# A change to a kernel

A Trainium2 kernel in Tile for eight cores. Each change is traced through the code before it is run; then its result is given, and at the end why.

## The inputs

From the reference program:

~~~python
kernel_name = 'mk_adaln_d1_jaxref_r8_cb75fe'
~~~

The reference program's inputs, by name, type and shape, before any split over the cores:

~~~text
L0_attn_hidden_states: bfloat16 [16, 256, 128]
L0_attn_in_proj_w: bfloat16 [128, 512]
L0_attn_conv_w: bfloat16 [256, 4]
L0_attn_conv_b: bfloat16 [256]
L0_attn_x_proj_w: bfloat16 [256, 96]
L0_attn_dt_proj_w: bfloat16 [64, 256]
L0_attn_dt_proj_b: bfloat16 [256]
L0_attn_dt_ln_w: bfloat16 [64]
L0_attn_b_ln_w: bfloat16 [16]
L0_attn_c_ln_w: bfloat16 [16]
L0_attn_A_log: bfloat16 [256, 16]
L0_attn_D_skip: bfloat16 [256]
L0_attn_out_proj_w: bfloat16 [256, 128]
L0_attn_input_ln_w: bfloat16 [128]
L0_attn_pre_moe_ln_w: bfloat16 [128]
L0_attn_gate_w: bfloat16 [128, 512]
L0_attn_up_w: bfloat16 [128, 512]
L0_attn_down_w: bfloat16 [512, 128]
L0_ffn_w1s: bfloat16 [128, 512]
L0_ffn_w2s: bfloat16 [128, 512]
L0_ffn_w3s: bfloat16 [512, 128]
L0_ffn_W1: bfloat16 [8, 128, 512]
L0_ffn_W2: bfloat16 [8, 128, 512]
L0_ffn_W3: bfloat16 [8, 512, 128]
L0_ffn_Wg: bfloat16 [128, 8]
L0_c: bfloat16 [16, 128]
L0_wmod: bfloat16 [128, 768]
~~~

## The kernel

This version passes the check below.

~~~python
import concourse.bass as bass
import concourse.tile as tile
from concourse import mybir
F32 = mybir.dt.float32
F32R = mybir.dt.float32r
F16 = mybir.dt.float16
BF16 = mybir.dt.bfloat16
AF = mybir.ActivationFunctionType
ALU = mybir.AluOpType
NB = 2
T = 256
P = 128
NS = 16
BIG = 1.0e36
LEAD = 8
def input_shard_spec():
    ax = ("core_a", "core_b", "hbm")
    return {
        "L0_attn_hidden_states": (ax, None, None),
        "L0_c": (ax, None),
    }
def kernel(tc, ins, outs):
    nc = tc.nc
    with tc.sbuf_pool(name="const", bufs=1) as cp, \
            tc.sbuf_pool(name="work", bufs=2) as wp, \
            tc.sbuf_pool(name="scan", bufs=3) as sp, \
            tc.psum_pool(name="pm", bufs=2) as pm, \
            tc.psum_pool(name="pd", bufs=2) as pd, \
            tc.psum_pool(name="pb", bufs=2) as pb, \
            tc.psum_pool(name="pacc", bufs=1) as pacc:
        body(tc, nc, ins, outs, cp, wp, sp, pm, pd, pb, pacc)
def body(tc, nc, ins, outs, cp, wp, sp, pm, pd, pb, pacc):
    V, S, G, PE, SY = nc.vector, nc.scalar, nc.gpsimd, nc.tensor, nc.sync
    A = lambda n: ins["L0_attn_" + n]
    Fi = lambda n: ins["L0_ffn_" + n]
    out = outs[0]
    LNEXP = "natural_log_exp_and_others"
    def ctile(shape, dt, name):
        return cp.tile(shape, dt, name=name)
    def mm(shape=None, dt=F32):
        return pm.tile(shape or [P, 512], dt, tag="mm", name="mm")
    col = lambda a: a.rearrange("(p o) -> p o", o=1)
    x_tok = ctile([P, NB, 2 * P], BF16, "x_tok")
    win = ctile([P, 512], BF16, "win")
    vecs = ctile([P, 8], BF16, "vecs")
    cT = ctile([P, NB], BF16, "cT")
    wmod = wp.tile([P, 768], BF16, tag="zt", name="wmod", bufs=1)
    cw = ctile([P, 2, 4], BF16, "cw")
    alog = ctile([P, 2, NS], BF16, "alog")
    xpw = ctile([P, 2, 96], BF16, "xpw")
    dtw0 = ctile([64, 256], BF16, "dtw0")
    brow0 = ctile([1, 256], BF16, "brow0")
    wout0 = ctile([P, 2, P], BF16, "wout0")
    wg0 = ctile([P, 512], BF16, "wg0")
    wu0 = ctile([P, 512], BF16, "wu0")
    wd0 = ctile([P, 4, P], BF16, "wd0")
    wgate0 = ctile([P, 8], BF16, "wgate0")
    W1 = ctile([P, 9 * 512], BF16, "W1")
    W2 = ctile([P, 9 * 512], BF16, "W2")
    W3 = ctile([P, 9 * 512], BF16, "W3")
    V.memset(vecs[:], 0.0)
    SY.dma_start(out=x_tok[:], in_=A("hidden_states")[:, :, :].rearrange("b (p j) h -> p b (j h)", j=2))
    S.dma_start(out=cT[:], in_=ins["L0_c"][:, :].rearrange("b d -> d b"))
    S.preload_act_table_set(LNEXP)
    SY.dma_start(out=wmod[:], in_=ins["L0_wmod"][:, :])
    SY.dma_start(out=win[:], in_=A("in_proj_w")[:, :])
    SY.dma_start(out=cw[:], in_=A("conv_w")[:, :].rearrange("(c p) k -> p c k", p=P))
    SY.dma_start(out=vecs[:, 0:1], in_=col(A("input_ln_w")[:]))
    SY.dma_start(out=alog[:], in_=A("A_log")[:, :].rearrange("(c p) n -> p c n", p=P))
    SY.dma_start(out=vecs[:, 5:7], in_=A("conv_b")[:].rearrange("(c p) -> p c", p=P))
    SY.dma_start(out=xpw[:], in_=A("x_proj_w")[:, :].rearrange("(c p) m -> p c m", p=P))
    SY.dma_start(out=vecs[0:64, 4:5], in_=col(A("dt_ln_w")[:]))
    SY.dma_start(out=vecs[64:80, 4:5], in_=col(A("b_ln_w")[:]))
    SY.dma_start(out=vecs[96:112, 4:5], in_=col(A("c_ln_w")[:]))
    SY.dma_start(out=dtw0[:], in_=A("dt_proj_w")[:, :])
    SY.dma_start(out=brow0[:, :], in_=A("dt_proj_b")[:].rearrange("(o f) -> o f", o=1))
    SY.dma_start(out=vecs[:, 2:4], in_=A("D_skip")[:].rearrange("(c p) -> p c", p=P))
    SY.dma_start(out=wout0[:], in_=A("out_proj_w")[:, :].rearrange("(c p) m -> p c m", p=P))
    SY.dma_start(out=vecs[:, 1:2], in_=col(A("pre_moe_ln_w")[:]))
    SY.dma_start(out=wg0[:], in_=A("gate_w")[:, :])
    SY.dma_start(out=wu0[:], in_=A("up_w")[:, :])
    SY.dma_start(out=wd0[:], in_=A("down_w")[:, :].rearrange("(c p) m -> p c m", p=P))
    SY.dma_start(out=wgate0[:], in_=Fi("Wg")[:, :])
    SY.dma_start(out=W3[:, 4096:4608].rearrange("p (c m) -> p c m", c=4), in_=Fi("w3s")[:, :].rearrange("(c p) m -> p c m", p=P))
    SY.dma_start(out=W1[:, 4096:4608], in_=Fi("w1s")[:, :])
    SY.dma_start(out=W2[:, 4096:4608], in_=Fi("w2s")[:, :])
    SY.dma_start(out=W1[:, 0:4096].rearrange("p (e i) -> p e i", e=8), in_=Fi("W1")[:, :, :].rearrange("e h i -> h e i"))
    SY.dma_start(out=W2[:, 0:4096].rearrange("p (e i) -> p e i", e=8), in_=Fi("W2")[:, :, :].rearrange("e h i -> h e i"))
    SY.dma_start(out=W3[:, 0:4096].rearrange("p (e c m) -> p e c m", e=8, c=4),
                 in_=Fi("W3")[:, :, :].rearrange("e (c p) m -> p e c m", p=P))
    def diag(out_ap, in_ap, n):
        G.affine_select(out=out_ap, in_=in_ap, pattern=[[0, n], [-1, P]], compare_op=ALU.is_equal,
                        fill=0.0, base=0, channel_multiplier=1)
    def rsq(src, eps, name):
        l = wp.tile([P, T], F32, tag="rsl", name=name + "l")
        S.activation(out=l[:], in_=src, func=AF.Ln, bias=eps[:])
        r = wp.tile([P, T], F32, tag="rsr", name=name + "r")
        S.activation(out=r[:], in_=l[:], func=AF.Exp, scale=-0.5)
        return r
    recv = ctile([P, NB, 8, T], BF16, "recv")
    send = ctile([P, NB, T], BF16, "send")
    onesf = ctile([P, P], F32, "onesf")
    identb = ctile([P, P], BF16, "identb")
    cent32 = ctile([P, P], F32, "cent32")
    centb = ctile([P, P], BF16, "centb")
    epsln = ctile([P, 1], F32, "epsln")
    epsr = ctile([P, 1], F32, "epsr")
    meanr = ctile([P, P], F32R, "meanr")
    wmod32 = wp.tile([P, 768], F32, tag="PT", name="wmod32", bufs=1)
    identh = ctile([P, P], F16, "identh")
    onesr = ctile([P, T], F32R, "onesr")
    vec32 = ctile([P, 8], F32, "vec32")
    lnw, premoe, catw = vec32[:, 0:1], vec32[:, 1:2], vec32[:, 4:5]
    mod = ctile([P, 6, NB], F32, "mod")
    Wk = ctile([P, 4, 256], F32R, "Wk")
    Wz = ctile([P, 256], F32R, "Wz")
    xw = ctile([P, 2, P], F32R, "xw")
    blk = ctile([P, P], F32R, "blk")
    dtw = ctile([P, 256], F32R, "dtw")
    brow = ctile([P, 256], F32R, "brow")
    aneg = ctile([P, 2, NS], F32, "aneg")
    dA = ctile([P, 2 * NS, P], F32R, "dA")
    dD = ctile([P, 2, P], F32R, "dD")
    ones16 = ctile([P, P], F16, "ones16")
    sel = ctile([P, NS, P], F16, "sel")
    wout = ctile([P, 2, P], F32R, "wout")
    wg = ctile([P, 512], F32R, "wg")
    wu = ctile([P, 512], F32R, "wu")
    wd = ctile([P, 4, P], F32R, "wd")
    wgate = ctile([P, 8], F32, "wgate")
    identf = ctile([P, P], F32, "identf")
    tri = ctile([P, P], F16, "tri")
    iotaS = ctile([P, 768], F16, "iotaS")
    iota8 = ctile([P, 8], F32, "iota8")
    thr = ctile([P, 3], F32, "thr")
    ce = ctile([P, 8], F32, "ce")
    ones8 = ctile([P, 8], F32, "ones8")
    mhalf = ctile([P, 2], F32, "mhalf")
    sg = ctile([P, NB], F32, "sg")
    ec = ctile([P, NB], F32, "ec")
    sc = ctile([P, NB], F32, "sc")
    wgp = [ctile([P, 8], F32, "wgp%d" % b) for b in range(NB)]
    L0 = [ctile([P, 8], F32, "L0%d" % b) for b in range(NB)]
    hns = [ctile([P, T + 4], F32R, "hn%d" % b) for b in range(NB)]
    st = [dict() for _ in range(NB)]
    def setup_first():
        G.memset(onesf[:], 1.0)
        G.affine_select(out=identb[:], in_=onesf[:], pattern=[[-1, P]], compare_op=ALU.is_equal, fill=0.0,
                        base=0, channel_multiplier=1)
        V.memset(epsln[:], 1e-5)
        V.memset(epsr[:], 1e-6)
        V.memset(meanr[:].bitcast(F32), 1.0 / P)
        V.memset(ones16[:], 1.0)
        for b in range(NB):
            V.memset(hns[b][:, 0:4].bitcast(F32), 0.0)
        V.tensor_scalar(out=cent32[:], in0=identb[:], scalar1=-1.0 / P, scalar2=None, op0=ALU.add)
        V.tensor_copy(out=centb[:], in_=cent32[:])
        G.affine_select(out=sel[:], in_=ones16[:].unsqueeze(1).to_broadcast([P, NS, P]),
                        pattern=[[-1, NS], [0, P]], compare_op=ALU.is_equal, fill=0.0, base=-96,
                        channel_multiplier=1)
    def setup_mod():
        S.activation(out=ec[:], in_=cT[:], func=AF.Exp, scale=-1.0)
        S.activation(out=ec[:], in_=ec[:], func=AF.Ln, bias=1.0)
        S.activation(out=ec[:], in_=ec[:], func=AF.Exp, scale=-1.0)
        V.tensor_tensor(out=sc[:], in0=ec[:], in1=cT[:], op=ALU.mult)
        V.tensor_copy(out=wmod32[:, 0:256], in_=wmod[:, 0:256])
    def mod_part(ks):
        pmod = mm([P, len(ks), NB])
        for i, k in enumerate(ks):
            PE.matmul(pmod[:, i, :], lhsT=wmod32[:, k * P:(k + 1) * P], rhs=sc[:], start=True, stop=True)
        for i, k in enumerate(ks):
            if k in (1, 4):
                V.tensor_scalar(out=mod[:, k, :], in0=pmod[:, i, :], scalar1=1.0, scalar2=None, op0=ALU.add)
            else:
                V.tensor_copy(out=mod[:, k, :], in_=pmod[:, i, :])
    def setup_wk():
        V.tensor_copy(out=vec32[:, 0:1], in_=vecs[:, 0:1])
        for h in range(2):
            if h:
                yield
            pw = pd.tile([P, 2, 256], F32, tag="pd", name="pw")
            for kk in range(2):
                for c in range(2):
                    PE.matmul(pw[:, kk, c * P:(c + 1) * P],
                              lhsT=cw[:, c, h * 2 + kk:h * 2 + kk + 1].to_broadcast([P, P]),
                              rhs=identb[:], start=True, stop=True)
            for kk in range(2):
                V.scalar_tensor_tensor(out=Wk[:, h * 2 + kk, :], in0=pw[:, kk, :], scalar=lnw, in1=win[:, 0:256],
                                       op0=ALU.mult, op1=ALU.mult)
        V.tensor_scalar(out=Wz[:], in0=win[:, 256:512], scalar1=lnw, scalar2=None, op0=ALU.mult)
    def setup_an():
        S.activation(out=aneg[:], in_=alog[:], func=AF.Exp)
        V.tensor_scalar(out=aneg[:], in0=aneg[:], scalar1=-1.0, scalar2=None, op0=ALU.mult)
        an2 = aneg[:].rearrange("p c n -> p (c n)")
        for i in range(0, 32, 8):
            diag(dA[:, i:i + 8, :], an2[:, i:i + 8].unsqueeze(2).to_broadcast([P, 8, P]), 8)
    def setup_b():
        V.memset(xw[:].bitcast(F32), 0.0)
        V.memset(dtw[:].bitcast(F32), 0.0)
        V.memset(brow[:].bitcast(F32), 0.0)
        V.memset(onesr[:].bitcast(F32), 1.0)
        V.memset(blk[:].bitcast(F32), 0.0)
        V.memset(blk[0:64, 0:64].bitcast(F32), 1.0 / 64)
        V.memset(blk[64:80, 64:80].bitcast(F32), 1.0 / 16)
        V.memset(blk[96:112, 96:112].bitcast(F32), 1.0 / 16)
        V.tensor_copy(out=vec32[:, 5:7], in_=vecs[:, 5:7])
        V.tensor_copy(out=vec32[:, 4:5], in_=vecs[:, 4:5])
        V.tensor_copy(out=xw[:, :, 0:80], in_=xpw[:, :, 0:80])
        V.tensor_copy(out=xw[:, :, 96:112], in_=xpw[:, :, 80:96])
        V.tensor_copy(out=dtw[0:64, :], in_=dtw0[:])
        V.tensor_copy(out=brow[0:1, :], in_=brow0[:])
        V.tensor_copy(out=identh[:], in_=identb[:])
    def setup_late():
        V.tensor_copy(out=vec32[:, 1:4], in_=vecs[:, 1:4])
        diag(dD[:], vec32[:, 2:4].unsqueeze(2).to_broadcast([P, 2, P]), 2)
        V.tensor_copy(out=wout[:], in_=wout0[:])
        V.tensor_scalar(out=wg[:], in0=wg0[:], scalar1=premoe, scalar2=None, op0=ALU.mult)
        V.tensor_scalar(out=wu[:], in0=wu0[:], scalar1=premoe, scalar2=None, op0=ALU.mult)
        V.tensor_copy(out=wd[:], in_=wd0[:])
        V.tensor_copy(out=wgate[:], in_=wgate0[:])
        V.memset(ones8[:], 1.0)
        V.memset(mhalf[:], -0.5)
        yield
        mod_part((2, 3, 4, 5))
        yield
        for k in (2, 5):
            V.tensor_scalar(out=sg[:], in0=mod[:, k, :], scalar1=0.0, scalar2=2.0, op0=ALU.is_ge, op1=ALU.mult)
            V.scalar_tensor_tensor(out=mod[:, k, :], in0=mod[:, k, :], scalar=-1.0, in1=mod[:, k, :], op0=ALU.mult, op1=ALU.max)
            V.tensor_scalar(out=mod[:, k, :], in0=mod[:, k, :], scalar1=0.25, scalar2=None, op0=ALU.max)
            V.scalar_tensor_tensor(out=mod[:, k, :], in0=sg[:], scalar=-1.0, in1=mod[:, k, :], op0=ALU.add, op1=ALU.mult)
        yield
        gws = []
        for b in range(NB):
            gw = wp.tile([P, 8], F32, tag="gw", name="gw")
            V.tensor_scalar(out=gw[:], in0=wgate[:], scalar1=mod[:, 4, b:b + 1], scalar2=None, op0=ALU.mult)
            gws.append(gw)
        pw = mm([P, 2, 2, 8])
        for b in range(NB):
            PE.matmul(pw[:, b, 0, :], lhsT=cent32[:], rhs=gws[b][:], start=True, stop=True)
            PE.matmul(pw[:, b, 1, :], lhsT=mod[:, 3, b:b + 1].to_broadcast([P, P]), rhs=wgate[:], start=True, stop=True)
        yield
        for b in range(NB):
            V.tensor_copy(out=wgp[b][:], in_=pw[:, b, 0, :])
            V.tensor_copy(out=L0[b][:], in_=pw[:, b, 1, :])
        yield
    def setup_pool():
        G.affine_select(out=identf[:], in_=onesf[:], pattern=[[-1, P]], compare_op=ALU.is_equal, fill=0.0,
                        base=0, channel_multiplier=1)
        G.affine_select(out=tri[:], in_=ones16[:], pattern=[[1, P]], compare_op=ALU.is_gt, fill=0.0,
                        base=0, channel_multiplier=-1)
        G.iota(iotaS[:], pattern=[[1, 768]], base=0, channel_multiplier=0, allow_small_or_imprecise_dtypes=True)
        G.iota(iota8[:], pattern=[[1, 8]], base=0, channel_multiplier=0, allow_small_or_imprecise_dtypes=True)
        G.iota(thr[:], pattern=[[64, 3]], base=64, channel_multiplier=0, allow_small_or_imprecise_dtypes=True)
        G.iota(ce[:], pattern=[[-64, 8]], base=448, channel_multiplier=0, allow_small_or_imprecise_dtypes=True)
        G.tensor_copy(out=wmod32[:, 256:768], in_=wmod[:, 256:768])
    def pre_a(b):
        d = st[b]
        pt = mm([P, T])
        for j in range(2):
            PE.matmul(pt[:, j::2], lhsT=x_tok[:, b, j * P:(j + 1) * P], rhs=identb[:], start=True, stop=True)
        xT = ctile([P, T], BF16, "xT%d" % b)
        S.copy(out=xT[:], in_=pt[:])
        yield
        pxc = (pb if b else pacc).tile([P, T], F32, tag="pb" if b else "F0", name="pxc")
        PE.matmul(pxc[:], lhsT=centb[:], rhs=xT[:], start=True, stop=True)
        sq = wp.tile([P, T], F32R, tag="sq", name="sq")
        S.activation(out=sq[:], in_=pxc[:], func=AF.Square)
        yield
        pv = mm([P, T])
        PE.matmul(pv[:], lhsT=meanr[:], rhs=sq[:], start=True, stop=True)
        r = rsq(pv[:], epsln, "ln1")
        yield
        h0 = wp.tile([P, T], F32, tag="h0", name="h0")
        V.scalar_tensor_tensor(out=h0[:], in0=pxc[:], scalar=mod[:, 1, b:b + 1], in1=r[:], op0=ALU.mult, op1=ALU.mult)
        sq2 = wp.tile([P, T], F32R, tag="sq", name="sq2")
        S.activation(out=sq2[:], in_=h0[:], func=AF.Square, bias=mod[:, 0, b:b + 1])
        hT = ctile([P, T], F32, "hT%d" % b)
        G.tensor_scalar(out=hT[:], in0=h0[:], scalar1=mod[:, 0, b:b + 1], scalar2=None, op0=ALU.add)
        yield
        pv2 = mm([P, T])
        PE.matmul(pv2[:], lhsT=meanr[:], rhs=sq2[:], start=True, stop=True)
        r2 = rsq(pv2[:], epsr, "rms1")
        yield
        hn = hns[b]
        V.scalar_tensor_tensor(out=hn[:, 4:T + 4], in0=h0[:], scalar=mod[:, 0, b:b + 1], in1=r2[:], op0=ALU.add, op1=ALU.mult)
        d.update(xT=xT, hT=hT, hn=hn)
        yield
    def in_proj(b):
        d = st[b]
        pxs = pd.tile([P, 2, T], F32, tag="pd", name="pxs")
        for c in range(2):
            for k in range(4):
                PE.matmul(pxs[:, c, :], lhsT=Wk[:, k, c * P:(c + 1) * P], rhs=d["hn"][:, k + 1:k + 1 + T],
                          start=(k == 0), stop=(k == 3))
        d["pxs"] = pxs
    def x_silu(b):
        d = st[b]
        xs = ctile([P, 2, T], F32R, "xs%d" % b)
        for c in range(2):
            S.activation(out=xs[:, c, :], in_=d["pxs"][:, c, :], func=AF.Silu, bias=vec32[:, 5 + c:6 + c])
        d["xs"] = xs
    def z_proj(b):
        pz = pb.tile([P, 2, T], F32, tag="pb", name="pz")
        for c in range(2):
            PE.matmul(pz[:, c, :], lhsT=Wz[:, c * P:(c + 1) * P], rhs=st[b]["hn"][:, 4:T + 4], start=True, stop=True)
        st[b]["pz"] = pz
    def z_silu(b):
        zs = ctile([P, 2, T], F32, "zs%d" % b)
        S.activation(out=zs[:], in_=st[b]["pz"][:], func=AF.Silu)
        st[b]["zs"] = zs
    def x_proj(b):
        d = st[b]
        pp = pacc.tile([P, T], F32, tag="yp" if b else "F0", name="pp")
        for c in range(2):
            PE.matmul(pp[:], lhsT=xw[:, c, :], rhs=d["xs"][:, c, :], start=(c == 0), stop=(c == 1))
        sq3 = wp.tile([P, T], F32R, tag="sq", name="sq3")
        S.activation(out=sq3[:], in_=pp[:], func=AF.Square)
        d.update(pp=pp, sq3=sq3)
    def pre_c(b):
        d = st[b]
        xs, pp, sq3 = d["xs"], d["pp"], d["sq3"]
        pv3 = mm([P, T])
        PE.matmul(pv3[:], lhsT=blk[:], rhs=sq3[:], start=True, stop=True)
        r3 = rsq(pv3[:], epsr, "rms2")
        yield
        pn = wp.tile([P, T], F32R, tag="pn", name="pn", bufs=1)
        V.scalar_tensor_tensor(out=pn[:], in0=pp[:], scalar=catw, in1=r3[:], op0=ALU.mult, op1=ALU.mult)
        pnh = ctile([P, T], F16, "pnh%d" % b)
        V.tensor_copy(out=pnh[:], in_=pn[:])
        pdt = mm([P, 2, T])
        for c in range(2):
            PE.matmul(pdt[:, c, :], lhsT=dtw[:, c * P:(c + 1) * P], rhs=pn[:], start=True, stop=False)
            PE.matmul(pdt[:, c, :], lhsT=brow[:, c * P:(c + 1) * P], rhs=onesr[:], start=False, stop=True)
        pbt = pm.tile([P, 2, P], F16, tag="mm", name="pbt")
        for j in range(2):
            PE.transpose(pbt[:, j, :], pnh[:, j * P:(j + 1) * P], identh[:])
        sgd = wp.tile([P, 2, T], F32, tag="sgd", name="sgd", bufs=1)
        for c in range(2):
            S.activation(out=sgd[:, c, :], in_=pdt[:, c, :], func=AF.Abs)
            S.activation(out=sgd[:, c, :], in_=sgd[:, c, :], func=AF.Exp, scale=-1.0)
            S.activation(out=sgd[:, c, :], in_=sgd[:, c, :], func=AF.Ln, bias=1.0)
        yield
        BT = wp.tile([P, 2, NS], F16, tag="BT", name="BT")
        V.tensor_copy(out=BT[:], in_=pbt[:, :, 64:80])
        d["BT"], d["dB"] = BT, {}
        dt = ctile([P, 2, T], F32R, "dt%d" % b)
        u = wp.tile([P, 2, T], F16, tag="u", name="u", bufs=1)
        uT = ctile([P, 2, 2, P], F16, "uT%d" % b)
        d.update(dt=dt, uT=uT, pnh=pnh, a={}, Cb={})
        if b == 0:
            build_dB(b, 0)
            build_dB(b, 1)
        for c in range(2):
            V.scalar_tensor_tensor(out=dt[:, c, :], in0=pdt[:, c, :], scalar=0.0, in1=sgd[:, c, :], op0=ALU.max, op1=ALU.add)
            V.tensor_tensor(out=u[:, c, :], in0=dt[:, c, :], in1=xs[:, c, :], op=ALU.mult)
            V.memset(dt[:, c, 0:1].bitcast(F32), BIG)
            put = pm.tile([P, 2, P], F16, tag="mm", name="put")
            for j in range(2):
                PE.transpose(put[:, j, :], u[:, c, j * P:(j + 1) * P], identh[:])
            S.copy(out=uT[:, :, c, :], in_=put[:])
            yield
    def build_dB(b, i):
        d = st[b]
        q, j = divmod(i, 2)
        t = sp.tile([P, 4, P], F16, tag="dB", bufs=12, name="dB")
        diag(t[:], d["BT"][:, j, q * 4:(q + 1) * 4].unsqueeze(2).to_broadcast([P, 4, P]), 4)
        d["dB"][q, j] = t
    def front(b, u):
        d = st[b]
        c, q = divmod(u, 8)
        pa = pd.tile([P, 2, T], F32, tag="pd", name="pa")
        for i in range(2):
            PE.matmul(pa[:, i, :], lhsT=dA[:, c * NS + q * 2 + i, :], rhs=d["dt"][:, c, :], start=True, stop=True)
        a = sp.tile([P, 2 * T], F32, tag="a", bufs=LEAD + 2, name="a")
        S.activation(out=a[:], in_=pa[:].rearrange("p n t -> p (n t)"), func=AF.Exp)
        d["a"][u] = a
        if c == 0:
            pc = pd.tile([P, 2, T], F32, tag="pd", name="pc")
            for i in range(2):
                PE.matmul(pc[:, i, :], lhsT=sel[:, q * 2 + i, :], rhs=d["pnh"][:], start=True, stop=True)
            Cb = sp.tile([P, 2, T], F16, tag="Cb", bufs=10, name="Cb")
            S.copy(out=Cb[:], in_=pc[:])
            d["Cb"][q] = Cb
    def drive(b, u):
        d = st[b]
        c, q = divmod(u, 8)
        pbb = pb.tile([P, 2, T], F32, tag="pb", name="pbb")
        for j in range(2):
            PE.matmul(pbb[:, :, j * P:(j + 1) * P], lhsT=d["uT"][:, j, c, :],
                      rhs=d["dB"][q // 2, j][:, (q % 2) * 2:(q % 2) * 2 + 2, :], start=True, stop=True)
        d["pbb", u] = pbb
    def scan(b, u):
        d = st[b]
        q = u % 8
        hs = sp.tile([P, 2 * T], F16, tag="hs", bufs=4, name="hs")
        V.tensor_tensor_scan(out=hs[:], data0=d["a"][u][:], data1=d["pbb", u][:].rearrange("p n t -> p (n t)"), initial=0.0,
                             op0=ALU.mult, op1=ALU.add)
        hc = sp.tile([P, 2, T], F16, tag="hc", bufs=4, name="hc")
        eng = V if u == 15 and b == 1 else G
        eng.tensor_tensor(out=hc[:], in0=hs[:].rearrange("p (n t) -> p n t", n=2), in1=d["Cb"][q][:], op=ALU.mult)
        d["hc", u] = hc
    def collect(b, u):
        d = st[b]
        c, q = divmod(u, 8)
        if u == 0:
            d["yp"] = pacc.tile([P, 2, T], F32, tag="yp", name="yp")
            d["y2"] = ctile([P, 2, T], F32R, "y2%d" % b)
        yp, hc = d["yp"], d["hc", u]
        if q == 0:
            PE.matmul(yp[:, c, :], lhsT=dD[:, c, :], rhs=d["xs"][:, c, :], start=True, stop=False)
        for i in range(2):
            PE.matmul(yp[:, c, :], lhsT=identh[:], rhs=hc[:, i, :], start=False, stop=(q == 7 and i == 1))
    def gate(b, c):
        d = st[b]
        V.tensor_tensor(out=d["y2"][:, c, :], in0=d["yp"][:, c, :], in1=d["zs"][:, c, :], op=ALU.mult)
    def ff(b):
        d = st[b]
        F = pacc.tile([P, 512], F32, tag="yp" if b else "F0", name="F")
        fh = F[:, 0:T]
        ft = F[:, T:512].rearrange("p (j h) -> p j h", j=2)
        y2 = d["y2"]
        def acc(o, l, r, start=False, stop=False):
            PE.matmul(o, lhsT=l, rhs=r, start=start, stop=stop, skip_group_check=True)
        acc(fh, identf[:], d["hT"][:], start=True)
        for c in range(2):
            acc(fh, wout[:, c, :], y2[:, c, :])
        sq = wp.tile([P, T], F32R, tag="sq", name="sq")
        S.activation(out=sq[:], in_=fh, func=AF.Square)
        yield
        fpool, ftag = (pb, "pb") if b else (pm, "mm")
        def bank(shape):
            return fpool.tile(shape, F32, tag=ftag, name="fbank")
        pv = bank([P, T])
        PE.matmul(pv[:], lhsT=meanr[:], rhs=sq[:], start=True, stop=True)
        r = rsq(pv[:], epsr, "rms3")
        yield
        hn = wp.tile([P, T], F32R, tag="hn2", name="hn2", bufs=1)
        V.tensor_tensor(out=hn[:], in0=fh, in1=r[:], op=ALU.mult)
        act = wp.tile([P, 4, T], F32R, tag="act", name="act", bufs=1)
        def ffn(w):
            res = []
            for q in range(2):
                pg = bank([P, 2, T])
                for i in range(2):
                    k = q * 2 + i
                    PE.matmul(pg[:, i, :], lhsT=w[:, k * P:(k + 1) * P], rhs=hn[:], start=True, stop=True)
                res.append(pg)
            return res
        S.preload_act_table_set("silu_and_others")
        pgs = ffn(wg)
        sgs = []
        for q in range(2):
            sgg = wp.tile([P, 2, T], F32, tag="sgg", name="sgg")
            S.activation(out=sgg[:], in_=pgs[q][:], func=AF.Silu)
            sgs.append(sgg)
        S.preload_act_table_set("gelu_and_others" if b else LNEXP)
        if b == 0:
            yield
        pus = ffn(wu)
        yield
        for q in range(2):
            V.tensor_tensor(out=act[:, q * 2:q * 2 + 2, :], in0=pus[q][:], in1=sgs[q][:], op=ALU.mult)
            for k in (q * 2, q * 2 + 1):
                acc(fh, wd[:, k, :], act[:, k, :])
        yield
        x1 = wp.tile([P, T], F32, tag="x1", name="x1", bufs=1)
        V.scalar_tensor_tensor(out=x1[:], in0=fh, scalar=mod[:, 2, b:b + 1], in1=d["xT"][:], op0=ALU.mult, op1=ALU.add)
        pl = bank([P, 2, 8])
        for j in range(2):
            acc(ft[:, j, :], x1[:, j::2], identf[:])
        for j in range(2):
            PE.matmul(pl[:, j, :], lhsT=x1[:, j::2], rhs=wgp[b][:], start=True, stop=True)
        yield
        bs = wp.tile([P, 2, 6], F32, tag="bs", name="bs")
        ba = wp.tile([P, 2, 2], F32, tag="ba", name="ba")
        for j in range(2):
            V.bn_stats(out=bs[:, j, :], in_=ft[:, j, :])
        for j in range(2):
            V.bn_aggr(out=ba[:, j, :], in_=bs[:, j, :])
        ve = wp.tile([P, 2], F32, tag="ve", name="ve")
        V.tensor_scalar(out=ve[:], in0=ba[:, :, 1], scalar1=1e-5, scalar2=None, op0=ALU.add)
        r2 = wp.tile([P, 2], F32, tag="r2", name="r2")
        G.tensor_tensor(out=r2[:], in0=ve[:], in1=mhalf[:], op=ALU.pow)
        yield
        lg = wp.tile([P, 2, 8], F32, tag="lg", name="lg")
        mx = wp.tile([P, 2, 8], F32, tag="mx", name="mx")
        ix = wp.tile([P, 2, 8], mybir.dt.uint32, tag="ix", name="ix")
        xh = wp.tile([P, 2, P], F16, tag="xh", name="xh")
        for j in range(2):
            V.scalar_tensor_tensor(out=lg[:, j, :], in0=pl[:, j, :], scalar=r2[:, j:j + 1], in1=L0[b][:],
                                   op0=ALU.mult, op1=ALU.add)
        for j in range(2):
            V.max_with_indices(out_max=mx[:, j, :], out_indices=ix[:, j, :], in_=lg[:, j, :])
        ixf = wp.tile([P, 2, 1], F32, tag="ixf", name="ixf")
        V.tensor_copy(out=ixf[:], in_=ix[:, :, 0:1])
        V.tensor_scalar(out=xh[:, 0, :], in0=ft[:, 0, :], scalar1=ba[:, 0, 0:1], scalar2=r2[:, 0:1],
                        op0=ALU.subtract, op1=ALU.mult)
        oh = wp.tile([P, 2, 8], F16, tag="oh", name="oh")
        V.tensor_tensor(out=oh[:], in0=iota8[:].unsqueeze(1).to_broadcast([P, 2, 8]), in1=ixf[:].to_broadcast([P, 2, 8]),
                        op=ALU.is_equal)
        pr = bank([P, 3, 8])
        PE.matmul(pr[:, 2, :], lhsT=ones16[:], rhs=oh[:, 0, :], start=True, stop=False)
        PE.matmul(pr[:, 2, :], lhsT=ones16[:], rhs=oh[:, 1, :], start=False, stop=True)
        PE.matmul(pr[:, 0, :], lhsT=tri[:], rhs=oh[:, 0, :], start=True, stop=True)
        PE.matmul(pr[:, 1, :], lhsT=tri[:], rhs=oh[:, 1, :], start=True, stop=False)
        PE.matmul(pr[:, 1, :], lhsT=ones16[:], rhs=oh[:, 0, :], start=False, stop=True)
        V.tensor_scalar(out=xh[:, 1, :], in0=ft[:, 1, :], scalar1=ba[:, 1, 0:1], scalar2=r2[:, 1:2],
                        op0=ALU.subtract, op1=ALU.mult)
        d.update(xh=xh, acc=acc, ft=ft)
        yield
        gtt = wp.tile([P, 8, 3], F32, tag="gtt", name="gtt")
        V.tensor_tensor(out=gtt[:], in0=pr[:, 2, :].unsqueeze(2).to_broadcast([P, 8, 3]),
                        in1=thr[:].unsqueeze(1).to_broadcast([P, 8, 3]), op=ALU.is_gt)
        t1 = wp.tile([P, 2, 8], F32, tag="t1", name="t1")
        V.tensor_tensor(out=t1[:], in0=pr[:, 0:2, :], in1=oh[:], op=ALU.mult)
        nbk = wp.tile([P, 8, 1], F32, tag="nbk", name="nbk")
        V.tensor_reduce(out=nbk[:], in_=gtt[:], axis=mybir.AxisListType.X, op=ALU.add)
        nb2 = nbk[:].rearrange("p e o -> p (e o)")
        rk = wp.tile([P, 2, 1], F32, tag="rk", name="rk")
        V.tensor_reduce(out=rk[:], in_=t1[:], axis=mybir.AxisListType.X, op=ALU.add)
        inc = wp.tile([P, 8], F32, tag="inc", name="inc")
        V.tensor_tensor_scan(out=inc[:], data0=ones8[:], data1=nb2, initial=0.0, op0=ALU.mult, op1=ALU.add)
        if b == 0:
            yield
        dl = wp.tile([P, 8], F32, tag="dl", name="dl")
        V.tensor_tensor(out=dl[:], in0=inc[:], in1=nb2, op=ALU.subtract)
        t3 = wp.tile([P, 2, 1], F32, tag="t3", name="t3")
        V.scalar_tensor_tensor(out=t3[:], in0=ixf[:], scalar=64.0, in1=rk[:], op0=ALU.mult, op1=ALU.add)
        V.scalar_tensor_tensor(out=dl[:], in0=dl[:], scalar=64.0, in1=ce[:], op0=ALU.mult, op1=ALU.add)
        le = wp.tile([P, 3, 8], F32, tag="le", name="le")
        V.tensor_tensor(out=le[:], in0=inc[:].unsqueeze(1).to_broadcast([P, 3, 8]),
                        in1=iota8[:, 0:3].unsqueeze(2).to_broadcast([P, 3, 8]), op=ALU.is_le)
        t2 = wp.tile([P, 2, 8], F32, tag="t2", name="t2")
        V.tensor_tensor(out=t2[:], in0=oh[:], in1=dl[:].unsqueeze(1).to_broadcast([P, 2, 8]), op=ALU.mult)
        ef = wp.tile([P, 3], F32, tag="ef", name="ef")
        V.tensor_reduce(out=ef[:].unsqueeze(2), in_=le[:], axis=mybir.AxisListType.X, op=ALU.add)
        dd = wp.tile([P, 2, 1], F32, tag="dd", name="dd")
        V.tensor_reduce(out=dd[:], in_=t2[:], axis=mybir.AxisListType.X, op=ALU.add)
        ei = wp.tile([P, 3], mybir.dt.int32, tag="ei", name="ei")
        V.tensor_scalar(out=ei[:], in0=ef[:], scalar1=7.0, scalar2=None, op0=ALU.min)
        if b == 0:
            yield
        V.scalar_tensor_tensor(out=dd[:], in0=rk[:], scalar=64.0, in1=dd[:], op0=ALU.is_ge, op1=ALU.mult)
        pos = wp.tile([P, 2, 1], F32, tag="pos", name="pos")
        V.tensor_tensor(out=pos[:], in0=t3[:], in1=dd[:], op=ALU.add)
        Pm = wp.tile([P, 2, 768], F16, tag="Pm", name="Pm")
        for j in range(2):
            V.tensor_scalar(out=Pm[:, j, :], in0=iotaS[:], scalar1=pos[:, j, :], scalar2=None, op0=ALU.is_equal)
        d.update(Pm=Pm, ei=ei)
        yield
    def moe_shared(b):
        d = st[b]
        acc, ft, xh = d["acc"], d["ft"], d["xh"]
        g2, sb, gb = mod[:, 4, b:b + 1], mod[:, 3, b:b + 1], mod[:, 5, b:b + 1]
        pxt = mm([P, T])
        for j in range(2):
            PE.matmul(pxt[:, j * P:(j + 1) * P], lhsT=xh[:, j, :], rhs=identh[:], start=True, stop=True)
        h2 = wp.tile([P, T], F16, tag="h2", name="h2", bufs=1)
        S.activation(out=h2[:], in_=pxt[:], func=AF.Identity, scale=g2, bias=sb)
        gs = wp.tile([P, 4, T], BF16, tag="gs", name="gs", bufs=1)
        for q in range(2):
            p1 = pd.tile([P, 2, T], F32, tag="pd", name="p1")
            for i in range(2):
                k = 4096 + (q * 2 + i) * P
                PE.matmul(p1[:, i, :], lhsT=W1[:, k:k + P], rhs=h2[:], start=True, stop=True)
            ge = wp.tile([P, 2, T], F16, tag="ge", name="ge")
            S.activation(out=ge[:], in_=p1[:], func=AF.Gelu)
            p2 = pd.tile([P, 2, T], F32, tag="pd", name="p2")
            for i in range(2):
                k = 4096 + (q * 2 + i) * P
                PE.matmul(p2[:, i, :], lhsT=W2[:, k:k + P], rhs=h2[:], start=True, stop=True)
            yield
            V.tensor_tensor(out=gs[:, q * 2:q * 2 + 2, :], in0=p2[:], in1=ge[:], op=ALU.mult)
        pzs = mm([P, T])
        for k in range(4):
            PE.matmul(pzs[:], lhsT=W3[:, 4096 + k * P:4096 + (k + 1) * P], rhs=gs[:, k, :], start=(k == 0), stop=(k == 3))
        zsT = wp.tile([P, T], F16, tag="zsT", name="zsT", bufs=1)
        S.activation(out=zsT[:], in_=pzs[:], func=AF.Copy, scale=gb)
        yield
        for j in range(2):
            acc(ft[:, j, :], zsT[:, j * P:(j + 1) * P], identh[:])
        yield
    def moe_permute(b):
        d = st[b]
        xh, Pm = d["xh"], d["Pm"]
        g2, sb = mod[:, 4, b:b + 1], mod[:, 3, b:b + 1]
        _, d["eid"] = nc.values_load_multi_w_load_instructions(
            d["ei"][0:1, :], engines=[mybir.EngineType.PE], min_val=0, max_val=7,
            skip_runtime_bounds_check_because="the count of experts is clamped to 7 when it is written")
        xs = wp.tile([P, 704], F16, tag="xsl", name="xsl", bufs=1)
        for lo, hi in ((512, 704), (0, 512)):
            ps = mm([P, hi - lo])
            for j in range(2):
                PE.matmul(ps[:], lhsT=xh[:, j, :], rhs=Pm[:, j, lo:hi], start=(j == 0), stop=(j == 1))
            S.activation(out=xs[:, lo:hi], in_=ps[:], func=AF.Identity, scale=g2, bias=sb)
        d["xs2"] = xs
        zt = wp.tile([P, 768], F16, tag="zt", name="zt", bufs=1)
        G.memset(zt[:, 704:768], 0.0)
        d["zt"] = zt
        yield
    def moe_experts(b):
        d = st[b]
        acc, ft, Pm, xs, zt, eid = d["acc"], d["ft"], d["Pm"], d["xs2"], d["zt"], d["eid"]
        gb = mod[:, 5, b:b + 1]
        PT = wp.tile([P, 6, T], F16, tag="PT", name="PT", bufs=1)
        z = wp.tile([P, 6, P], F16, tag="z", name="z", bufs=1)
        zp = {}
        gus = {}
        order = (8, 9, 10, 0, 1, 2, 3, 4, 5, 6, 7)
        def wsl(e, W, k):
            return W[:, e * 512 + k * P:e * 512 + (k + 1) * P] if e < 8 else W[:, bass.ds(eid[e - 8] * 512 + k * P, P)]
        def third(e):
            if e in (8, 0, 4):
                zp["t"] = mm([P, 256])
            o = (e % 4) * 64
            for k in range(4):
                PE.matmul(zp["t"][:, o:o + 64], lhsT=wsl(e, W3, k), rhs=gus[e][:, k, :], start=(k == 0), stop=(k == 3))
            if e in (10, 3, 7):
                lo, n = {10: (512, 192), 3: (0, 256), 7: (256, 256)}[e]
                S.activation(out=zt[:, lo:lo + n], in_=zp["t"][:, 0:n], func=AF.Copy, scale=gb)
        def back1(s0):
            pz = mm([P, 2, P], F16)
            for s in range(2):
                PE.transpose(pz[:, s, :], zt[:, (s0 + s) * P:(s0 + s + 1) * P], identh[:])
            return pz
        def back2(s0, pz, stop=False):
            V.tensor_copy(out=z[:, s0:s0 + 2, :], in_=pz[:])
            for s in range(s0, s0 + 2):
                for j in range(2):
                    acc(ft[:, j, :], PT[:, s, j * P:(j + 1) * P], z[:, s, :], stop=(stop and s == s0 + 1 and j == 1))
        pks, ges = {}, {}
        ppt = None
        pz = None
        def finish(i):
            e = order[i]
            gus[e] = wp.tile([P, 4, 64], F16, tag="gu", name="gu", bufs=3)
            V.tensor_tensor(out=gus[e][:], in0=pks[i][:, 1, :, :], in1=ges[i][:], op=ALU.mult)
            third(e)
        for i, e in enumerate(order):
            xe = xs[:, e * 64:(e + 1) * 64]
            pool, tag = (pb, "pb") if b and i % 4 >= 2 else (pd, "pd")
            pk = pool.tile([P, 2, 4, 64], F32, tag=tag, name="pk")
            for m, W in enumerate((W1, W2)):
                for k in range(4):
                    PE.matmul(pk[:, m, k, :], lhsT=wsl(e, W, k), rhs=xe, start=True, stop=True)
            ge = wp.tile([P, 4, 64], F16, tag="ge2", name="ge2", bufs=3)
            S.activation(out=ge[:], in_=pk[:, 0, :, :], func=AF.Gelu)
            pks[i], ges[i] = pk, ge
            if i >= 1:
                finish(i - 1)
            if i in (1, 4):
                h = 1 if i == 1 else 0
                ppt = mm([P, 3, T], F16)
                for s in range(3):
                    for j in range(2):
                        PE.transpose(ppt[:, s, j * P:(j + 1) * P], Pm[:, j, (h * 3 + s) * P:(h * 3 + s + 1) * P], identh[:])
            if i in (2, 5):
                h = 1 if i == 2 else 0
                V.tensor_copy(out=PT[:, h * 3:h * 3 + 3, :], in_=ppt[:])
            if i == 5:
                pz = back1(4)
            if i == 6:
                back2(4, pz)
            if i == 8:
                pz = back1(0)
            if i == 9:
                back2(0, pz)
            yield
        finish(10)
        yield
        pz = back1(2)
        back2(2, pz, stop=True)
        yield
        V.tensor_copy(out=send[:, b, :], in_=ft.rearrange("p j h -> p (j h)"))
        yield
    def chain(*gens):
        for g in gens:
            yield from g
    def take(g, n=1):
        for _ in range(n):
            if next(g, 0) == 0:
                return False
        return True
    with tc.manual_schedule(engines={mybir.EngineType.Activation, mybir.EngineType.PE, mybir.EngineType.DVE, mybir.EngineType.Pool}):
        setup_first()
        p0, p1, wk, late = pre_a(0), pre_a(1), setup_wk(), setup_late()
        take(p0)
        take(p1)
        take(p0)
        setup_mod()
        take(p1)
        take(p0)
        mod_part((0, 1))
        take(p1)
        take(p0)
        take(wk)
        setup_an()
        take(p1)
        take(p0)
        take(wk)
        setup_pool()
        take(p1)
        S.preload_act_table_set("silu_and_others")
        take(p0)
        take(p1)
        in_proj(0)
        setup_b()
        x_silu(0)
        z_proj(0)
        z_silu(0)
        x_proj(0)
        in_proj(1)
        x_silu(1)
        z_proj(1)
        x_proj(1)
        z_silu(1)
        S.preload_act_table_set(LNEXP)
        take(late)
        c0, c1 = pre_c(0), pre_c(1)
        take(c0)
        take(late)
        take(c0)
        take(late)
        take(c0)
        front(0, 0)
        drive(0, 0)
        front(0, 1)
        take(c0)
        nf, nd = 2, 2
        others = chain(c1, late)
        ff0 = ff(0)
        m0 = None
        for g in range(32):
            if g + 1 < 32:
                drive(*divmod(g + 1, 16))
            want = min(g + (3 if g < 6 else 3 + 2 * (g - 5)), g + LEAD + 1, 32)
            while nf < want:
                front(*divmod(nf, 16))
                nf += 1
            if g >= 2 and g != 17:
                collect(*divmod(g - 2, 16))
            if g == 16:
                collect(0, 15)
            while nd < min(8, g * 2 + 4):
                build_dB(0, nd)
                nd += 1
            scan(*divmod(g, 16))
            if g in (9, 25):
                gate(g // 16, 0)
            if g == 16:
                gate(0, 1)
            if 6 <= g < 14:
                build_dB(1, g - 6)
            if g < 16:
                take(others)
            else:
                if g == 16:
                    for _ in others:
                        pass
                if not take(ff0) and nf == 32:
                    if m0 is None:
                        S.preload_act_table_set("gelu_and_others")
                        m0 = chain(moe_shared(0), moe_permute(0), moe_experts(0))
                    take(m0)
        collect(1, 14)
        collect(1, 15)
        gate(1, 1)
        for _ in ff0:
            pass
        S.preload_act_table_set(LNEXP)
        f1 = ff(1)
        take(f1, 4)
        if m0 is None:
            m0 = chain(moe_shared(0), moe_permute(0), moe_experts(0))
        while "xh" not in st[1]:
            take(f1)
            take(m0, 2)
        for _ in m0:
            pass
        s1 = moe_shared(1)
        take(s1)
        for _ in f1:
            pass
        for _ in moe_permute(1):
            pass
        take(s1)
        e1 = moe_experts(1)
        take(e1, 2)
        for _ in s1:
            pass
        for _ in e1:
            pass
    with tc.collective(replica_groups=[list(range(8))], shared_outs=[recv[:]], sems=2) as cc:
        for b in range(NB):
            cc.remote_dma_broadcast_einops(recv[:, b, :, :], send[:, b, :], remote_sem=cc.sems[b], repeat="R p f -> S p R f")
        for b in range(NB):
            cc.wait_inc(cc.sems[b], 16, acquire=[recv[:, b, :, :]])
            SY.dma_start(out=out[:, :, :].rearrange("(r b) (p j) h -> b p r (j h)", b=NB, j=2)[b], in_=recv[:, b, :, :])
~~~

## The check

Each version is built for the chip and then run in the instruction-level simulator with its race detector on. The run must end, and the outputs must be finite and agree with the reference within bounds. A version can fail by a data race, a semaphore race, a deadlock, NaN or inf, wrong values, a read of memory that it has not written, or a refusal by the build. The simulator fills memory that was never written with NaN and refuses most reads of bytes that still belong to an earlier tile. Tile gives a tile its slot at its first write; tiles of one tag take their slots in the order in which the code first writes them, while other ready work may be reordered; a deadlock over slots is found when the kernel is built.

## Change 1, to the kernel above

~~~diff
--- before.py
+++ after.py
@@ -143,7 +143,15 @@
     L0 = [ctile([P, 8], F32, "L0%d" % b) for b in range(NB)]
     hns = [ctile([P, T + 4], F32R, "hn%d" % b) for b in range(NB)]
     st = [dict() for _ in range(NB)]
+    zeros = ctile([P, T], BF16, "zeros")
+    keep = {}
+    def warm(n):
+        for _ in range(n):
+            PE.matmul(keep["o"], lhsT=zeros[:, 0:P], rhs=zeros[:], start=keep["start"], stop=True, skip_group_check=True)
     def setup_first():
+        V.memset(zeros[:], 0.0)
+        keep.update(o=pacc.tile([P, T], F32, tag="yp", name="keep")[:], start=True)
+        warm(8)
         G.memset(onesf[:], 1.0)
         G.affine_select(out=identb[:], in_=onesf[:], pattern=[[-1, P]], compare_op=ALU.is_equal, fill=0.0,
                         base=0, channel_multiplier=1)
@@ -229,11 +237,13 @@
             V.tensor_scalar(out=mod[:, k, :], in0=mod[:, k, :], scalar1=0.25, scalar2=None, op0=ALU.max)
             V.scalar_tensor_tensor(out=mod[:, k, :], in0=sg[:], scalar=-1.0, in1=mod[:, k, :], op0=ALU.add, op1=ALU.mult)
         yield
+        yield
         gws = []
         for b in range(NB):
             gw = wp.tile([P, 8], F32, tag="gw", name="gw")
             V.tensor_scalar(out=gw[:], in0=wgate[:], scalar1=mod[:, 4, b:b + 1], scalar2=None, op0=ALU.mult)
             gws.append(gw)
+        yield
         pw = mm([P, 2, 2, 8])
         for b in range(NB):
             PE.matmul(pw[:, b, 0, :], lhsT=cent32[:], rhs=gws[b][:], start=True, stop=True)
@@ -327,6 +337,7 @@
         V.scalar_tensor_tensor(out=pn[:], in0=pp[:], scalar=catw, in1=r3[:], op0=ALU.mult, op1=ALU.mult)
         pnh = ctile([P, T], F16, "pnh%d" % b)
         V.tensor_copy(out=pnh[:], in_=pn[:])
+        yield
         pdt = mm([P, 2, T])
         for c in range(2):
             PE.matmul(pdt[:, c, :], lhsT=dtw[:, c * P:(c + 1) * P], rhs=pn[:], start=True, stop=False)
@@ -347,13 +358,13 @@
         u = wp.tile([P, 2, T], F16, tag="u", name="u", bufs=1)
         uT = ctile([P, 2, 2, P], F16, "uT%d" % b)
         d.update(dt=dt, uT=uT, pnh=pnh, a={}, Cb={})
-        if b == 0:
-            build_dB(b, 0)
-            build_dB(b, 1)
+        yield
+        yield
         for c in range(2):
             V.scalar_tensor_tensor(out=dt[:, c, :], in0=pdt[:, c, :], scalar=0.0, in1=sgd[:, c, :], op0=ALU.max, op1=ALU.add)
             V.tensor_tensor(out=u[:, c, :], in0=dt[:, c, :], in1=xs[:, c, :], op=ALU.mult)
             V.memset(dt[:, c, 0:1].bitcast(F32), BIG)
+            yield
             put = pm.tile([P, 2, P], F16, tag="mm", name="put")
             for j in range(2):
                 PE.transpose(put[:, j, :], u[:, c, j * P:(j + 1) * P], identh[:])
@@ -363,7 +374,11 @@
         d = st[b]
         q, j = divmod(i, 2)
         t = sp.tile([P, 4, P], F16, tag="dB", bufs=12, name="dB")
-        diag(t[:], d["BT"][:, j, q * 4:(q + 1) * 4].unsqueeze(2).to_broadcast([P, 4, P]), 4)
+        col = d["BT"][:, j, q * 4:(q + 1) * 4].unsqueeze(2).to_broadcast([P, 4, P])
+        if i < 4:
+            V.tensor_tensor(out=t[:], in0=identh[:].unsqueeze(1).to_broadcast([P, 4, P]), in1=col, op=ALU.mult)
+        else:
+            diag(t[:], col, 4)
         d["dB"][q, j] = t
     def front(b, u):
         d = st[b]
@@ -418,25 +433,34 @@
         F = pacc.tile([P, 512], F32, tag="yp" if b else "F0", name="F")
         fh = F[:, 0:T]
         ft = F[:, T:512].rearrange("p (j h) -> p j h", j=2)
-        y2 = d["y2"]
+        d["fh"] = fh
         def acc(o, l, r, start=False, stop=False):
             PE.matmul(o, lhsT=l, rhs=r, start=start, stop=stop, skip_group_check=True)
+        fpool, ftag = (pb, "pb") if b else (pm, "mm")
+        def bank(shape):
+            return fpool.tile(shape, F32, tag=ftag, name="fbank")
+        def hot(n):
+            if b:
+                warm(n)
         acc(fh, identf[:], d["hT"][:], start=True)
+        yield
+        y2 = d["y2"]
         for c in range(2):
             acc(fh, wout[:, c, :], y2[:, c, :])
         sq = wp.tile([P, T], F32R, tag="sq", name="sq")
         S.activation(out=sq[:], in_=fh, func=AF.Square)
-        yield
-        fpool, ftag = (pb, "pb") if b else (pm, "mm")
-        def bank(shape):
-            return fpool.tile(shape, F32, tag=ftag, name="fbank")
+        hot(3)
+        yield
+        yield
         pv = bank([P, T])
         PE.matmul(pv[:], lhsT=meanr[:], rhs=sq[:], start=True, stop=True)
         r = rsq(pv[:], epsr, "rms3")
+        hot(8)
         yield
         hn = wp.tile([P, T], F32R, tag="hn2", name="hn2", bufs=1)
         V.tensor_tensor(out=hn[:], in0=fh, in1=r[:], op=ALU.mult)
         act = wp.tile([P, 4, T], F32R, tag="act", name="act", bufs=1)
+        yield
         def ffn(w):
             res = []
             for q in range(2):
@@ -454,22 +478,28 @@
             S.activation(out=sgg[:], in_=pgs[q][:], func=AF.Silu)
             sgs.append(sgg)
         S.preload_act_table_set("gelu_and_others" if b else LNEXP)
-        if b == 0:
-            yield
+        hot(4)
+        yield
+        yield
         pus = ffn(wu)
+        hot(3)
         yield
         for q in range(2):
             V.tensor_tensor(out=act[:, q * 2:q * 2 + 2, :], in0=pus[q][:], in1=sgs[q][:], op=ALU.mult)
-            for k in (q * 2, q * 2 + 1):
-                acc(fh, wd[:, k, :], act[:, k, :])
+        yield
+        for k in range(4):
+            acc(fh, wd[:, k, :], act[:, k, :])
+        hot(3)
         yield
         x1 = wp.tile([P, T], F32, tag="x1", name="x1", bufs=1)
         V.scalar_tensor_tensor(out=x1[:], in0=fh, scalar=mod[:, 2, b:b + 1], in1=d["xT"][:], op0=ALU.mult, op1=ALU.add)
+        yield
         pl = bank([P, 2, 8])
         for j in range(2):
             acc(ft[:, j, :], x1[:, j::2], identf[:])
         for j in range(2):
             PE.matmul(pl[:, j, :], lhsT=x1[:, j::2], rhs=wgp[b][:], start=True, stop=True)
+        hot(6)
         yield
         bs = wp.tile([P, 2, 6], F32, tag="bs", name="bs")
         ba = wp.tile([P, 2, 2], F32, tag="ba", name="ba")
@@ -481,6 +511,7 @@
         V.tensor_scalar(out=ve[:], in0=ba[:, :, 1], scalar1=1e-5, scalar2=None, op0=ALU.add)
         r2 = wp.tile([P, 2], F32, tag="r2", name="r2")
         G.tensor_tensor(out=r2[:], in0=ve[:], in1=mhalf[:], op=ALU.pow)
+        yield
         yield
         lg = wp.tile([P, 2, 8], F32, tag="lg", name="lg")
         mx = wp.tile([P, 2, 8], F32, tag="mx", name="mx")
@@ -498,15 +529,16 @@
         oh = wp.tile([P, 2, 8], F16, tag="oh", name="oh")
         V.tensor_tensor(out=oh[:], in0=iota8[:].unsqueeze(1).to_broadcast([P, 2, 8]), in1=ixf[:].to_broadcast([P, 2, 8]),
                         op=ALU.is_equal)
+        V.tensor_scalar(out=xh[:, 1, :], in0=ft[:, 1, :], scalar1=ba[:, 1, 0:1], scalar2=r2[:, 1:2],
+                        op0=ALU.subtract, op1=ALU.mult)
+        d.update(xh=xh, acc=acc, ft=ft)
+        yield
         pr = bank([P, 3, 8])
         PE.matmul(pr[:, 2, :], lhsT=ones16[:], rhs=oh[:, 0, :], start=True, stop=False)
         PE.matmul(pr[:, 2, :], lhsT=ones16[:], rhs=oh[:, 1, :], start=False, stop=True)
         PE.matmul(pr[:, 0, :], lhsT=tri[:], rhs=oh[:, 0, :], start=True, stop=True)
         PE.matmul(pr[:, 1, :], lhsT=tri[:], rhs=oh[:, 1, :], start=True, stop=False)
         PE.matmul(pr[:, 1, :], lhsT=ones16[:], rhs=oh[:, 0, :], start=False, stop=True)
-        V.tensor_scalar(out=xh[:, 1, :], in0=ft[:, 1, :], scalar1=ba[:, 1, 0:1], scalar2=r2[:, 1:2],
-                        op0=ALU.subtract, op1=ALU.mult)
-        d.update(xh=xh, acc=acc, ft=ft)
         yield
         gtt = wp.tile([P, 8, 3], F32, tag="gtt", name="gtt")
         V.tensor_tensor(out=gtt[:], in0=pr[:, 2, :].unsqueeze(2).to_broadcast([P, 8, 3]),
@@ -521,6 +553,7 @@
         inc = wp.tile([P, 8], F32, tag="inc", name="inc")
         V.tensor_tensor_scan(out=inc[:], data0=ones8[:], data1=nb2, initial=0.0, op0=ALU.mult, op1=ALU.add)
         if b == 0:
+            yield
             yield
         dl = wp.tile([P, 8], F32, tag="dl", name="dl")
         V.tensor_tensor(out=dl[:], in0=inc[:], in1=nb2, op=ALU.subtract)
@@ -539,6 +572,7 @@
         ei = wp.tile([P, 3], mybir.dt.int32, tag="ei", name="ei")
         V.tensor_scalar(out=ei[:], in0=ef[:], scalar1=7.0, scalar2=None, op0=ALU.min)
         if b == 0:
+            yield
             yield
         V.scalar_tensor_tensor(out=dd[:], in0=rk[:], scalar=64.0, in1=dd[:], op0=ALU.is_ge, op1=ALU.mult)
         pos = wp.tile([P, 2, 1], F32, tag="pos", name="pos")
@@ -633,9 +667,8 @@
         pz = None
         def finish(i):
             e = order[i]
-            gus[e] = wp.tile([P, 4, 64], F16, tag="gu", name="gu", bufs=3)
+            gus[e] = wp.tile([P, 4, 64], F16, tag="gu", name="gu", bufs=4)
             V.tensor_tensor(out=gus[e][:], in0=pks[i][:, 1, :, :], in1=ges[i][:], op=ALU.mult)
-            third(e)
         for i, e in enumerate(order):
             xe = xs[:, e * 64:(e + 1) * 64]
             pool, tag = (pb, "pb") if b and i % 4 >= 2 else (pd, "pd")
@@ -648,6 +681,8 @@
             pks[i], ges[i] = pk, ge
             if i >= 1:
                 finish(i - 1)
+            if i >= 2:
+                third(order[i - 2])
             if i in (1, 4):
                 h = 1 if i == 1 else 0
                 ppt = mm([P, 3, T], F16)
@@ -657,16 +692,18 @@
             if i in (2, 5):
                 h = 1 if i == 2 else 0
                 V.tensor_copy(out=PT[:, h * 3:h * 3 + 3, :], in_=ppt[:])
-            if i == 5:
+            if i == 6:
                 pz = back1(4)
-            if i == 6:
+            if i == 7:
                 back2(4, pz)
-            if i == 8:
+            if i == 9:
                 pz = back1(0)
-            if i == 9:
+            if i == 10:
                 back2(0, pz)
             yield
         finish(10)
+        third(6)
+        third(7)
         yield
         pz = back1(2)
         back2(2, pz, stop=True)
@@ -721,29 +758,49 @@
         take(late)
         take(c0)
         take(late)
+        take(c0, 2)
+        build_dB(0, 0)
+        build_dB(0, 1)
+        build_dB(0, 2)
+        for i in range(4, 8):
+            build_dB(0, i)
+        take(c0, 2)
+        front(0, 0)
         take(c0)
-        front(0, 0)
         drive(0, 0)
+        build_dB(0, 3)
         front(0, 1)
         take(c0)
-        nf, nd = 2, 2
+        nf = 2
         others = chain(c1, late)
         ff0 = ff(0)
         m0 = None
+        def fill():
+            nonlocal m0
+            if g < 16:
+                take(others)
+                return
+            if not take(ff0) and nf == 32:
+                if m0 is None:
+                    S.preload_act_table_set("gelu_and_others")
+                    m0 = chain(moe_permute(0), moe_shared(0), moe_experts(0))
+                take(m0)
         for g in range(32):
             if g + 1 < 32:
                 drive(*divmod(g + 1, 16))
-            want = min(g + (3 if g < 6 else 3 + 2 * (g - 5)), g + LEAD + 1, 32)
-            while nf < want:
+            if nf < min(32, g + LEAD + 1):
                 front(*divmod(nf, 16))
                 nf += 1
             if g >= 2 and g != 17:
                 collect(*divmod(g - 2, 16))
             if g == 16:
                 collect(0, 15)
-            while nd < min(8, g * 2 + 4):
-                build_dB(0, nd)
-                nd += 1
+            if g == 15:
+                for _ in others:
+                    pass
+                take(ff0)
+            if g != 16:
+                fill()
             scan(*divmod(g, 16))
             if g in (9, 25):
                 gate(g // 16, 0)
@@ -751,41 +808,40 @@
                 gate(0, 1)
             if 6 <= g < 14:
                 build_dB(1, g - 6)
-            if g < 16:
-                take(others)
-            else:
-                if g == 16:
-                    for _ in others:
-                        pass
-                if not take(ff0) and nf == 32:
-                    if m0 is None:
-                        S.preload_act_table_set("gelu_and_others")
-                        m0 = chain(moe_shared(0), moe_permute(0), moe_experts(0))
-                    take(m0)
+            if g != 16:
+                fill()
+            if g >= 8 and nf < min(32, g + LEAD + 1):
+                front(*divmod(nf, 16))
+                nf += 1
         collect(1, 14)
+        f1 = ff(1)
         collect(1, 15)
         gate(1, 1)
+        keep.update(o=st[0]["fh"], start=False)
         for _ in ff0:
             pass
         S.preload_act_table_set(LNEXP)
-        f1 = ff(1)
-        take(f1, 4)
+        take(f1, 2)
         if m0 is None:
-            m0 = chain(moe_shared(0), moe_permute(0), moe_experts(0))
+            m0 = chain(moe_permute(0), moe_shared(0), moe_experts(0))
+        take(f1, 7)
         while "xh" not in st[1]:
             take(f1)
-            take(m0, 2)
+            take(m0)
+        s1 = moe_shared(1)
+        while take(f1):
+            take(m0)
         for _ in m0:
-            pass
-        s1 = moe_shared(1)
-        take(s1)
-        for _ in f1:
             pass
         for _ in moe_permute(1):
             pass
+        e1 = moe_experts(1)
         take(s1)
-        e1 = moe_experts(1)
-        take(e1, 2)
+        take(e1)
+        take(s1)
+        take(e1)
+        take(s1)
+        take(e1)
         for _ in s1:
             pass
         for _ in e1:
~~~

### Trace

1. Hunks in order.
- `zeros`, `keep`, `warm(n)`: a BF16 [128,256] const tile, a PE helper, and eight warm matmuls into a `pacc` "yp" tile.
- `setup_late`: two added yields, around the `gw` multiplies.
- `pre_c`: one yield before `pdt`; the two `build_dB` calls become two yields; one yield per `c` before `put`.
- `build_dB`: i < 4 goes to VectorE, as `identh` times a column.
- `ff`: `d["fh"]`, the `y2` lookup moved, `hot` calls, many yields, `xh[:, 1, :]` moved before `pr`.
- `moe_experts`: `gu` bufs 4, `third` delayed by one trip, `back1`/`back2` shifted.
- Driver: new takes of `c0`, new `build_dB` placement, `fill()`, new tail order.

2. Warm matmuls. `V.memset(zeros[:], 0.0)` writes the operand first. `keep["o"]` sits in tag "yp", whose next tile is `pp` for b=1, long after. With `start=True` the output is zeros and nobody reads it. That closes on the memset. From `keep.update(o=st[0]["fh"], start=False)` onward, zeros are added to `fh` of b=0, where the bits are set by `acc(fh, identf[:], d["hT"][:], start=True)`. The PSUM page of the Trainium skill says a matmul without `first_mm` adds where the bit is set, so the values hold. `ft` in the same bank keeps its bits, since no bit is cleared. The F0 tag has no tile after `F` of b=0, so the later accesses still name its slot. Closed.

3. `setup_late` yields: 1 after `mhalf`, 2 after `mod_part`, 3 after the sign work, 4 the added one, 5 after `gw`, 6 after the `pw` matmuls, 7 after the copies. The driver takes three before the loop, and `for _ in others` at g=15 drains the rest. `wgp` and `L0` are thus written before `ff0` reaches them. Closed by that drain.

4. `pre_c` steps, counted after the change:
- Y1 after `r3`.
- Y2 after `V.tensor_copy(out=pnh[:], in_=pn[:])`.
- Y3 after the `sgd` activations.
- Y4 and Y5 after `d.update(dt=dt, uT=uT, ...)`.
- c=0: Y6 after `V.memset(dt[:, c, 0:1]...)`, Y7 after `S.copy(out=uT[:, :, c, :], in_=put[:])`.
- c=1: Y8 after the memset, Y9 after the `uT` copy.
That is nine steps; the passing version has four (r3, sgd, c=0, c=1).

5. Does the driver advance `c0` nine times? In the driver's order: `take(c0)` gives 1, after the first `take(late)`. The next `take(c0)`, between the two `take(late)` lines, gives 2. `take(c0, 2)` gives 4, so `BT`, `d["BT"]` and `d["dB"]` exist when `build_dB(0, 0)` follows. The second `take(c0, 2)` gives 6, so `dt[:, 0, :]` exists for `front(0, 0)`. `take(c0)` gives 7, so `uT[:, :, 0, :]` exists for `drive(0, 0)`. After `front(0, 1)` the last `take(c0)` gives 8.
The total is eight. `c0` then stands at Y8: `dt[:, 1, :]`, `u[:, 1, :]` and the BIG column are written, but the transposes into `put` and the copy into `uT[:, :, 1, :]` are not traced.

6. Is `c0` advanced anywhere later? `others = chain(c1, late)` names only `c1` and `late`. `fill()` takes `others`, `ff0` and `m0`. The drain at g=15 is over `others`. The tail uses `ff0`, `f1`, `m0`, `s1` and `e1`. No line names `c0` after the eighth take, so the ninth step never runs for b=0.

7. Who reads the missing half? `drive(b, u)` has `c, q = divmod(u, 8)` and `lhsT=d["uT"][:, j, c, :]`. At g=0 the loop calls `drive(0, 1)`, with c=0: good. At g=6 it calls `drive(0, 7)`, with c=0: good. At g=7 it calls `drive(0, 8)`, with c=1: `uT0[:, 0, 1, :]` and `uT0[:, 1, 1, :]`. `uT0` is a `ctile` in the bufs=1 pool with its own name, so no other tile fills its bytes; its only writer is the `S.copy` in `pre_c(0)`. The read meets bytes never written, on every schedule. Units 8 to 15 of batch 0 all repeat it.
Downstream, `pbb` feeds `tensor_tensor_scan`, then `hc`, `collect`, `gate(0, 1)` and the output of batch 0, so NaN would follow if the read itself were let through.

8. For b=1, `others` is drained with `for _ in others`, so `c1` runs all nine steps, and `uT1` is complete before `drive(1, 0)`, which is called at g=15 before that drain. Is `uT1[:, :, 0, :]` written by then? `fill()` runs twice per trip, so after g=0..4 `c1` has had ten takes. Closed.

9. Remaining places. `build_dB(0, 0)` needs `identh`, written in `setup_b` earlier. dB order 0,1,2,4..7,3, eight tiles of twelve, holds. `front` runs at most LEAD ahead, with `a` bufs 10. `nonlocal m0` binds `body`'s variable, set to None before `fill` is defined.

10. `ff0` is entered at g=15, after `identf`, into F0, whose `pp` of b=0 was read in Y2. `y2` is looked up after the first yield, and g=16 skips `fill`, so both halves of `y2` are gated before g=17.

11. Experts: trip i runs `third(order[i-2])`. Expert 10 is done at i=4 and `back1(4)` comes at i=6; expert 3 at i=8 and `back1(0)` at i=9; `third(6)` and `third(7)` follow `finish(10)`. With `gu` bufs=4, at most two are live across a trip. Closed.

12. Weighing. The only fault found is certain: eight takes for nine steps leave `uT0[:, :, 1, :]` unwritten, and `drive(0, 8)` reads it at g=7. No slot cycle appeared that would stop the build earlier. The forecast is a read of memory never written; the neighbouring possibility is that it is reported as the NaN it carries into the scan.

Verdict before the run: it reads memory that it has not written, or goes out of bounds (chance of passing: 3 in 100).

### Result

The version read memory that it had not written, or went out of bounds.

~~~text
concourse.bass_interp.WorkerFailure: Worker process crashed during simulation: 1 (exit code 1), 2 (exit code 1), 3 (exit code 1), 4 (exit code 1), 5 (exit code 1), 6 (exit code 1), 7 (exit code 1), 8 (exit code 1)
Worker 1 raised RuntimeError: Attempt to read data for sbuf tensor uT0_444 (id: 104) accessed memory that's uninitialized
(The other workers' errors are in this exception's `raised`, and on stderr.)
~~~

## Trying a fix

Steps 5 to 7 found this fault: the message's uninitialized `uT0_444` is batch 0's `uT`, whose c=1 half is unwritten because `c0` gets eight takes for nine steps. A repair must supply the ninth before `drive(0, 8)`.

~~~diff
--- before.py
+++ after.py
@@ -771,5 +771,5 @@
         build_dB(0, 3)
         front(0, 1)
-        take(c0)
+        take(c0, 2)
         nf = 2
         others = chain(c1, late)
~~~

The ninth step traces the c=1 transposes and the copy into `uT0` before the loop, so `drive(0, 8)` finds both halves written. It also finishes with `u`, which has one buffer, before `c1` rewrites it, and adds one `put` in tag "mm", where the other live tile is at most `pdt`. No count of slots changes elsewhere. The risk left is a second fault in the reordered tail, which the stopped run may not have reached. Chance of passing: 88 in 100.

The patched version passed the check.

The run confirms that the ninth advance before the loop is enough for the check, which the later lines also pass; the patched version was not run on a chip. The patch cures the fault: the missing transposes and the copy are now issued. It gives up no part of the change, and orders nothing beyond issuing the last step of `c0` before the loop. `drive(0, 8)` is not the only bound on that step: `u` has one buffer, so the step must also come before `c1` transposes its own `u`, which the seventh take of `others` does at g=3. No run tested the hunks of the change one by one.

## Why change 1 failed

The rule comes from the code: a generator's lines exist in the program only if the driver resumes it past the yield before them. Before the change four yields met four takes, and the work of both halves stood ahead of those yields, so the last take issued the second copy. A chip would be harmed as well: by the code, units 8 to 15 of batch 0 would multiply whatever the bytes held instead of `u` (not run).

The trace in hindsight. Steps 4 to 7 decided it, and recounted they hold. Step 3 closes on the wrong line, and step 8 opens on the same one: before the loop `others` has thirteen yields left (nine of `c1`, four of `late`), and two takes a trip exhaust it by g=6, so the drain at g=15 finds nothing left; `wgp` and `L0` are still written long before `ff0` reads them. The result settles the doubt in step 12 between an uninitialized read and a NaN reported later: the read itself was refused. It also shows that the build gave a program, so the build found no slot deadlock. The later places of steps 8 to 11 are not shown by the failing run; the patched version passed with those lines unchanged.

To carry over. When a change adds yields to a generator that a driver advances by hand, count its yields against all the advances it gets on every path, and check that the lines behind the last yield before a reader are issued before that reader.
